# A change to a kernel

A Trainium2 kernel in raw Bass. Each change is traced through the code before it is run; then its result is given, and at the end why.

## The inputs

From the reference program:

~~~python
kernel_name = 'mk_seq_preln_d2_jaxref_r8_de47d8'
~~~

The reference program's inputs, by name, type and shape:

~~~text
L0_attn_x: float32 [32, 256, 128]
L0_attn_Wa: float32 [128, 128]
L0_attn_Wx: float32 [128, 128]
L0_attn_ba: float32 [128]
L0_attn_bx: float32 [128]
L0_attn_Lam: float32 [128]
L0_ffn_router_w: float32 [128, 14]
L0_ffn_w1: float32 [14, 128, 256]
L0_ffn_b1: float32 [14, 256]
L0_ffn_w2: float32 [14, 256, 128]
L0_ffn_b2: float32 [14, 128]
L1_attn_in_proj_w: float32 [800, 128]
L1_attn_conv_w: float32 [512, 1, 4]
L1_attn_conv_b: float32 [512]
L1_attn_dt_bias: float32 [32]
L1_attn_A_log: float32 [32]
L1_attn_D: float32 [32]
L1_attn_norm_w: float32 [256]
L1_attn_out_proj_w: float32 [128, 256]
L1_ffn_norm_scale: float32 [128]
L1_ffn_gate_w: float32 [128, 8]
L1_ffn_gate_b: float32 [8]
L1_ffn_mlp1_w: float32 [8, 128, 512]
L1_ffn_mlp1_b: float32 [8, 512]
L1_ffn_mlp2_w: float32 [8, 256, 128]
L1_ffn_mlp2_b: float32 [8, 128]
~~~

## The kernel

This version passes the check below. Parts that the changes do not touch are left out, as marked.

~~~python
from contextlib import ExitStack
import concourse.bass as bass
from concourse import mybir
F32 = mybir.dt.float32
BF16 = mybir.dt.bfloat16
I32 = mybir.dt.int32
ALU = mybir.AluOpType
ACT = mybir.ActivationFunctionType
AX = mybir.AxisListType
P = 128
D = 128
SEQ = 256
NB = 32
NT = NB * SEQ // P
# ... lines 15 to 20 left out
NH, HD, ST, DI = 32, 8, 128, 256
Q = 64
NC = SEQ // Q
CONV = DI + 2 * ST
# ... lines 25 to 38 left out
def early(j, n):
    return isinstance(j, int) and j < n
def pipeline(eng, n, stages, depth=2, at_turn=None):
    last = max(lag for lag, _ in stages)
    first = -(-(last + depth) // depth) * depth
    def step(turn, u, t=None):
        for lag, stage in stages:
            if t is None or 0 <= t - lag < n:
                stage((turn * depth) + (u - lag), (u - lag) % depth, turn + (u - lag) // depth)
# ... lines 48 to 61 left out
def timeline(pieces):
    return [(int(at // 8), piece) for at, piece in sorted(pieces, key=lambda x: x[0] % 8)]
def setup(nc, m, d):
    with ExitStack() as ctx:
# ... lines 66 to 74 left out
        def _(e):
# ... lines 76 to 85 left out
            dm(m.hv[0:NH, 0:1], col(d.L1_attn_dt_bias))
            dm(m.hv[0:NH, 1:2], col(d.L1_attn_A_log))
# ... lines 88 to 92 left out
            dm(m.Dh[:], d.L1_attn_D.rearrange("(o h) -> o h", o=1).broadcast_to([P, NH]))
# ... lines 94 to 97 left out
            dm(m.b2a[:], d.L0_ffn_b2.rearrange("(o e) f -> o e f", o=1).broadcast_to([P, E0, D]))
# ... lines 99 to 102 left out
        def _(e):
# ... lines 104 to 116 left out
            for b in range(2):
                c(e.memset(m.rh[:, b, :], 0.0))
                for r in range(3):
                    v = m.rh[32 * r:32 * r + 32, b, :].rearrange("p (h l) -> p h l", l=Q)
                    c(e.affine_select(out=v, in_=v, compare_op=ALU.not_equal, fill=-1.0, base=0,
                                      pattern=[[-1, NH], [0, Q]], channel_multiplier=1))
# ... lines 123 to 140 left out
            c(e.memset(m.cst[:, 0:1], -0.5 * LN8))
            c(e.memset(m.cst[:, 1:2], 0.25))
            c(e.memset(m.cst[:, 2:3], 1.0))
            c(e.memset(m.cst[:, 3:4], 0.0))
# ... lines 145 to 148 left out
        def _(e):
# ... lines 150 to 155 left out
            c(e.activation(m.hv[0:NH, 2:3], m.hv[0:NH, 1:2], ACT.Exp))
            c(e.mul(m.hv[0:NH, 3:4], m.hv[0:NH, 2:3], -1.0))
# ... lines 158 to 160 left out
        def _(e):
# ... lines 162 to 167 left out
        def _(e):
# ... lines 169 to 178 left out
def rglru(nc, m, d):
    W = TPS * P
    with ExitStack() as ctx:
        sb = lambda n, s: ctx.enter_context(nc.sbuf_tensor("r_" + n, s, F32))
        ps = lambda n: ctx.enter_context(nc.psum_tensor("r_" + n, [P, 512], F32))
        sem = lambda n: m.sem("r_" + n)
        xn, hn = sb("xn", [P, 2, TPS, D]), sb("hn", [P, 2, TPS, D])
        xnT, hT = sb("xnT", [P, 4, W]), sb("hT", [P, 2, W])
        tr, ti, ex, at, sq, rt, gi, bt, yf = (sb(n, [P, 2, W]) for n in
            ("tr", "ti", "ex", "at", "sq", "rt", "gi", "bt", "yf"))
# ... lines 189 to 192 left out
        (s_mva, s_xn, s_xT, s_xnT, s_gates, s_tr, s_ti, s_ex, s_at, s_sq, s_rt, s_gi, s_y, s_yT, s_x1, s_mvb, s_hn,
         s_hT, s_hTs, s_log, s_lgd, s_hst0, s_hst1, c_st, c_rs, c_rs2, c_bt) = (sem(n) for n in
            ("mva", "xn", "xT", "xnT", "gates", "tr", "ti", "ex", "at", "sq", "rt", "gi", "y", "yT", "x1", "mvb",
             "hn", "hT", "hTs", "log", "lgd", "hst0", "hst1", "cst", "crs", "crs2", "cbt"))
# ... lines 197 to 200 left out
        def _(e):
# ... lines 202 to 225 left out
            def decay(j, b, q):
                e.wait_ge(s_ex, j + 1)
                e.tensor_scalar(at[:, b, :], ex[:, b, :], m.vec[:, 4:5], 1.0, ALU.mult, ALU.min).then_inc(s_at, 1)
                e.wait_ge(s_at, j + 1)
                e.tensor_tensor(sq[:, b, :], at[:, b, :], at[:, b, :], ALU.mult).then_inc(s_sq, 1)
# ... lines 231 to 233 left out
            def scan(j, b, q):
# ... lines 235 to 238 left out
                for g in range(2):
                    v = slice(g * SEQ, (g + 1) * SEQ)
                    ins = e.tensor_tensor_scan(yf[:, b, v], at[:, b, v], bt[:, b, v], 0.0, ALU.mult, ALU.add)
# ... lines 242 to 254 left out
            def logits(j, b, q):
                e.wait_ge(s_log, j + 1)
                e.tensor_copy(m.lg0[:, bass.ds(j * TPS, TPS), :],
# ... lines 258 to 260 left out
        def _(e):
# ... lines 262 to 273 left out
        def _(e):
# ... lines 275 to 283 left out
        def _(e):
            def turn_x(j, b, q):
# ... lines 286 to 305 left out
            def turn_h(j, b, q):
# ... lines 307 to 312 left out
            def logits(j, b, q):
# ... lines 314 to 316 left out
                for t in range(TPS):
                    ins = e.matmul(pL[:, t * E0:(t + 1) * E0], hT[:, b, t * P:(t + 1) * P], m.Wr[:], start=True, stop=True)
                ins.then_inc(s_log, 1)
            pipeline(e, NS1, [(3, turn_y), (1, gates), (4, turn_h), (4, logits), (0, turn_x)])
        @block.scalar
        def _(e):
# ... lines 323 to 327 left out
            def tanhs(j, b, q):
                e.wait_ge(s_gates, j + 1)
                e.activation(tr[:, b, :], pR[:], ACT.Tanh, bias=m.vec[:, 5:6], scale=0.5).then_inc(s_tr, 1)
                e.activation(ti[:, b, :], pI[:], ACT.Tanh, bias=m.vec[:, 6:7], scale=0.5).then_inc(s_ti, 1)
                e.wait_ge(s_tr, j + 1)
                e.activation(ex[:, b, :], tr[:, b, :], ACT.Exp, bias=m.cst[:, 0:1], scale=-0.5 * LN8).then_inc(s_ex, 1)
            def root(j, b, q):
                e.wait_ge(s_sq, j + 1)
                e.activation(rt[:, b, :], sq[:, b, :], ACT.Sqrt, bias=m.cst[:, 1:2], scale=-0.25).then_inc(s_rt, 1)
            def ht(j, b, q):
                e.wait_ge(s_hT, j + 1)
                e.copy(hT[:, b, :], pH[:]).then_inc(s_hTs, 1)
            pipeline(e, NS1, [(2, root), (1, tanhs), (4, ht), (0, xnt)])
def route(nc, m, d, layer):
    E, K, NJ = ((E0, 1, NJ0), (E1, 2, NJ1))[layer]
    lg = (m.lg0, m.lg1)[layer]
    with ExitStack() as ctx:
        sb = lambda n, s, t=F32: ctx.enter_context(nc.sbuf_tensor(f"o{layer}_" + n, s, t))
        sem = lambda n: m.sem(f"o{layer}_" + n)
        G = E * NT
        oh = [sb(f"oh{k}", [P, E, NT]) for k in range(K)]
        oha = sb("oha", [P, E, NT], BF16)
        tmp, tmp2, tot, inc, at0 = (sb(n, [P, E, NT]) for n in ("tmp", "tmp2", "tot", "inc", "at0"))
# ... lines 351 to 354 left out
        n, nt_, tc, off = sb("n", [P, E]), sb("nt", [P, E]), sb("tc", [P, E]), sb("off", [P, E])
        ni = sb("ni", [P, E], I32)
        te = sb("te", [1, NJ, E])
        tef = sb("tef", [1, NJ])
        mb, ma = sb("mb", [P, 4, P]), sb("ma", [P, 4, NJ])
        half = E // 2
# ... lines 361 to 365 left out
        lgv = lg[:].rearrange("p t k -> p k t")
        bc_t = lambda a: a.unsqueeze(1).broadcast_to([P, E, NT])
        bc_e = lambda a: a.unsqueeze(2).broadcast_to([P, E, NT])
        @block.vector
        def _(e):
# ... lines 371 to 373 left out
            for k in range(K):
                c(e.tensor_reduce(mx[:, k, :], cur.rearrange("p k t -> p t k"), AX.X, ALU.max))
                c(e.tensor_tensor(tmp[:], cur, bc_t(mx[:, k, :]), ALU.is_equal))
                c(e.tensor_scalar(tmp2[:], bc_e(m.ioc[:, 0:E]), 64.0, None, ALU.subtract))
# ... lines 378 to 411 left out
            c(e.tensor_tensor(n[:, 1:E], off[:, 1:E], off[:, 0:E - 1], ALU.subtract))
# ... lines 413 to 415 left out
            c(e.tensor_tensor_scan(tc[:], tmp2[:, 0, 0:E], nt_[:], 0.0, ALU.mult, ALU.add))
# ... lines 417 to 434 left out
            c(e.tensor_tensor(te[:], m.ioc[0:1, 0:NJ].unsqueeze(2).broadcast_to([1, NJ, E]),
                              tc[0:1, :].unsqueeze(1).broadcast_to([1, NJ, E]), ALU.is_ge))
            c(e.tensor_reduce(tef[:], te[:], AX.X, ALU.add))
            c(e.tensor_scalar((m.ex0, m.ex1)[layer][:, 8:8 + NJ], tef[:], float(E - 1), None, ALU.min))
# ... lines 439 to 458 left out
        def _(e):
            e.wait_ge(s_oh, 2)
            v = tmp[:] if K == 1 else mx[:, 1, :]
            e.activation(v, v, ACT.Exp).then_inc(s_ex, 1)
        @block.tensor
        def _(e):
# ... lines 465 to 482 left out
def experts(nc, m, d, layer):
    E, NJ, F = ((E0, NJ0, F0), (E1, NJ1, F1))[layer]
    hd, ys = ((m.h0, m.y0), (m.h1, m.y1))[layer]
# ... lines 486 to 488 left out
    with ExitStack() as ctx:
        sb = lambda n, f, t=F32: ctx.enter_context(nc.sbuf_tensor(f"e{layer}_" + n, [P, R, f], t))
        ps = lambda n: ctx.enter_context(nc.psum_tensor(f"e{layer}_" + n, [P, 2, 512], F32))
        sem = lambda n: m.sem(f"e{layer}_" + n)
        ix, xs, xT = sb("ix", 1, I32), sb("xs", D), sb("xT", D)
        hb, hh, hT = sb("hb", F), sb("hh", 256), sb("hT", 256)
        g, sg, ln, gl = (sb(n, 256) for n in ("g", "sg", "ln", "gl"))
        yo = sb("yo", D)
        pX, pH, pT, pY = ps("pX"), ps("pH"), ps("pT"), ps("pY")
        s_xTp, s_xT, s_h, s_hb, s_hh, s_hTp, s_hT, s_y, s_yo, s_gm, s_sg, s_ln, s_gl, s_ix = (
            sem(n) for n in ("xTp", "xT", "h", "hb", "hh", "hTp", "hT", "y", "yo", "gm", "sg", "ln", "gl", "ix"))
# ... lines 500 to 503 left out
        def expert_registers(e):
            regs = [e.alloc_register(f"expert{layer}_{i}") for i in range(2 * R)]
            def load(turn):
                e.load(regs, ex[0:1, bass.ds(turn * R, 2 * R)])
            def expert(b, lag):
                u = (b + lag) % R
                return e.snap(regs[2 * R + u - lag], min_val=0, max_val=E - 1)
            return load, expert
        @block.gpsimd
        def _(e):
            def index(j, b, q):
                if not early(j, R):
                    e.wait_ge(s_gat[b], q * 16)
                alone(e, m)
                e.tensor_copy(ix[:, b, :], src[:, bass.ds(j, 1)]).then_inc(s_ix, 1)
            def gather(j, b, q):
# ... lines 520 to 523 left out
                e.indirect_dma_start(xs[:, b, :], None, hd, bass.IndirectOffsetOnAxis(ap=ix[:, b, :], axis=0)).then_inc(s_gat[b], 16)
# ... lines 525 to 530 left out
            pipeline(e, NJ, [(1, gather), (0, index)] + [(6, swiglu)] * layer, R)
        @block.tensor
        def _(e):
            load_experts, expert = expert_registers(e)
            def turn_x(j, b, q):
# ... lines 536 to 538 left out
                e.transpose(pX[:, b % 2, 0:P], xs[:, b, :], m.ident[:]).then_inc(s_xTp, 1)
# ... lines 540 to 545 left out
            def turn_h(j, b, q):
# ... lines 547 to 552 left out
            def down(j, b, q):
# ... lines 554 to 557 left out
                for c in range(2):
                    ins = e.matmul(pY[:, b % 2, 0:P], hT[:, b, c * P:(c + 1) * P],
                                   w2[:, bass.ds(r * 2 + c, 1), :].rearrange("p o f -> p (o f)"), start=c == 0, stop=c == 1)
                ins.then_inc(s_y, 1)
            pipeline(e, NJ, [(7, turn_h), (3, turn_x), (DOWN, down), (UP, up)], R, load_experts)
        @block.scalar
        def _(e):
# ... lines 565 to 569 left out
            def act(j, b, q):
# ... lines 571 to 575 left out
                else:
# ... lines 577 to 579 left out
                    e.activation(sg[:, b, :], g[:, b, :], ACT.Sigmoid, scale=1.702).then_inc(s_sg, 1)
            def ht(j, b, q):
# ... lines 582 to 584 left out
                e.copy(hT[:, b, :], pT[:, b % 2, 0:256]).then_inc(s_hT, 1)
            pipeline(e, NJ, [(7, ht), (3, xt), (5, act)], R)
        @block.vector
        def _(e):
# ... lines 589 to 604 left out
                e.wait_ge(s_gm, j + 1)
                e.wait_ge(s_ln, j + 1)
                e.scalar_tensor_tensor(out=gl[:, b, :], in0=ln[:, b, :], scalar=1.0, in1=g[:, b, :],
                                       op0=ALU.add, op1=ALU.mult).then_inc(s_gl, 1)
            def bias2(j, b, q):
                r = expert(b, DOWN)
                e.wait_ge(s_y, j + 1)
                if not early(j, R):
                    e.wait_ge(s_sto[b], q * 16)
                e.tensor_tensor(yo[:, b, :], pY[:, b % 2, 0:P], b2[:, bass.ds(r, 1), :].rearrange("p o f -> p (o f)"), ALU.add).then_inc(s_yo, 1)
            pipeline(e, NJ, [(DOWN, bias2)] + [(5, glu)] * layer + [(UP, bias1)] + [(UP, clip)] * layer, R, load_experts)
        @block.sync
        def _(e):
            def store(j, b, q):
                e.wait_ge(s_yo, j + 1)
                e.dma_start(ys[bass.ds(j * P, P), :], yo[:, b, :]).then_inc(s_sto[b], 16)
            pipeline(e, NJ, [(0, store)], R)
            for b in range(R):
                e.wait_ge(s_sto[b], 16 * (NJ // R))
def mamba(nc, m, d):
    with ExitStack() as ctx:
        sb = lambda n, s, t=F32: ctx.enter_context(nc.sbuf_tensor("m_" + n, s, t))
        sem = lambda n: m.sem("m_" + n)
        yg, un, uT = sb("yg", [P, 2, 2, D]), sb("un", [P, 2, 2, D]), sb("uT", [P, 2, SEQ])
# ... lines 629 to 635 stand in the diff
        ew, dtt = sb("ew", [P, 2, 2, 4, NH]), sb("dtt", [P, 2, 2, NH])
        xs, xd, sz = (sb(n, [P, 2, 2, DI]) for n in ("xs", "xd", "sz"))
# ... lines 638 to 647 stand in the diff
        k = {n: sem(n) for n in (
            "x2", "mva", "cst", "rs", "un", "uT_p", "uT", "conv_p", "dt_p", "z_p", "xp", "acc0", "acc", "xc", "sz",
            "dtr", "dtc", "sp", "dtv", "hmv", "hm", "acs", "p", "q", "lp", "rows", "argd", "arg", "E", "M", "D", "O",
            "t1", "xd0", "xd", "Y", "gt", "ss", "rr", "gT_p", "gT", "out", "x3", "mvc", "cst3", "rs3", "v", "h1",
            "hT_p", "hT", "gate", "lg", "x4", "hm_p", "ew", "xT_p", "cb_p", "xs", "cbs", "xdt", "xm", "xoff", "x23",
            "cbm", "idx", "yg", "dA", "rows0", "rows1", "w")}
        s_st = [sem("st0"), sem("st1")]
        block = ctx.enter_context(nc.Block())
        USES = {0: [(2, "ew"), (1, "uT"), (1, "acc0a")], 1: [(2, "acc0"), (5, "hT"), (4, "gT"), (2, "xs")],
                2: [(3, "t1"), (2, "sz"), (2, "cbs")], 3: [(5, "lg"), (1, "dtr"), (4, "x3")]}
        k["acc0a"] = sem("acc0a")
        def bank_free(e, n, me, j):
            uses = USES[n]
            at = [u[1] for u in uses].index(me)
            lag = uses[at][0]
            for back in range(1, len(uses) * 12):
                i = at - back
                other, name = uses[i % len(uses)]
                jj = j + (lag - other) + i // len(uses)
                if isinstance(j, int):
                    if jj < 0:
                        if i // len(uses) < -8:
                            return
                        continue
                    if jj >= NB:
                        continue
                e.wait_ge(k[name], jj + 1)
                return
        def tiles(j, n=2):
            return m.X[:, bass.ds(j * 2, n), :]
        row = lambda a: a.rearrange("p c d -> p (c d)")
        @block.sync
        def _(e):
            e.dma_start(m.w1b, d.L1_ffn_mlp1_w.rearrange("e p f -> p e f")).then_inc(k["w"], 16)
            e.dma_start(m.b1b, d.L1_ffn_mlp1_b.rearrange("(o e) f -> o e f", o=1).broadcast_to([P, E1, F1])).then_inc(k["w"], 16)
            e.dma_start(m.w2b, d.L1_ffn_mlp2_w.rearrange("e (c p) f -> p (e c) f", p=P)).then_inc(k["w"], 16)
            e.dma_start(m.b2b, d.L1_ffn_mlp2_b.rearrange("(o e) f -> o e f", o=1).broadcast_to([P, E1, D])).then_inc(k["w"], 16)
            for b in range(2):
                e.dma_start(m.junk[0:1, 4 + b:5 + b], d.x[0:1, b:b + 1]).then_inc(s_st[b], 16)
            def rows(t):
                def piece(j, b, q):
                    e.wait_ge(k["lp"], j + 1)
                    alone(e, m)
# ... lines 691 to 698 left out
            def store(j, b, q):
                e.wait_ge(k["h1"], j * 2 + 2)
                e.dma_start(m.h1d[bass.ds(j * SEQ, SEQ), :].rearrange("(c p) f -> p c f", p=P), h1[:, b]).then_inc(s_st[b], 16)
# ... lines 702 to 706 left out
        def _(e):
            def project_dt(j, b, q):
                e.wait_ge(k["uT"], j + 1)
                bank_free(e, 3, "dtr", j)
                e.matmul(bank[3][0:NH, 0:SEQ], m.WinT[:, 768:800], uT[:, b, :], start=True, stop=True).then_inc(k["dt_p"], 1)
            def project_conv(h):
                def piece(j, b, q):
                    bank_free(e, h, ("acc0a", "acc0")[h], j)
                    for c in range(2):
                        w = 256 + (2 * h + c) * P
                        ins = e.matmul(bank[h][:, c * SEQ:(c + 1) * SEQ], m.WinT[:, w:w + P], uT[:, b, :], start=True, stop=True)
                    ins.then_inc(k["conv_p"], 1)
                return piece
            def turn_u(j, b, q):
                e.wait_ge(k["un"], j * 2 + 2)
                bank_free(e, 0, "uT", j)
                for t in range(2):
                    ins = e.transpose(bank[0][:, t * P:(t + 1) * P], un[:, b, t, :], m.ident[:])
                ins.then_inc(k["uT_p"], 1)
            def exponents(u):
                def piece(j, b, q):
                    t = u // 4
                    if u % 4 == 0:
                        e.wait_ge(k[f"rows{t}"], j * 32 + 32)
                    if not (early(j, 1) and u < 2):
                        e.wait_ge(k["E"], j * 8 + (u - 1))
                    e.matmul(pArg[:, u % 2, :], m.lp[0:102, b, t * P:(t + 1) * P],
                             m.rh[0:102, t, (u % 4) * 512:(u % 4 + 1) * 512], start=True, stop=True).then_inc(k["arg"], 1)
                return piece
            def diagonal(u):
                def piece(j, b, q):
                    t = u // 4
                    e.wait_ge(k["M"], j * 8 + (u + 1))
                    if u == 0:
                        e.wait_ge(k["xm"], j * 2 + 2)
                    if u % 4 == 0 and not early(j, 1):
# ... lines 743 to 749 stand in the diff
            def off_diagonal(j, b, q):
                e.wait_ge(k["x23"], j + 1)
                e.wait_ge(k["xoff"], j + 1)
                e.wait_ge(k["cbs"], j + 1)
                bank_free(e, 2, "t1", j)
                alone(e, m)
                O = bank[2]
                e.matmul(O[Q:P, 0:DI], cbs[0:Q, b, Q:P], x1[:, b, :], start=True, stop=True)
                e.matmul(O[0:Q, DI:2 * DI], cbs[:, b, P:P + Q], x23[:, b, 0, :], start=True, stop=True)
                e.matmul(O[Q:P, DI:2 * DI], cbs[:, b, P + Q:2 * P], x23[:, b, 1, :], start=True, stop=False, skip_group_check=True)
                e.matmul(O[Q:P, DI:2 * DI], cbs[0:Q, b, 2 * P + Q:3 * P], x3b[:, b, :], start=False, stop=True,
                         skip_group_check=True).then_inc(k["O"], 1)
            def turn_decays(j, b, q):
                e.wait_ge(k["hm"], j + 1)
                e.wait_ge(k["dtv"], j + 1)
                bank_free(e, 0, "ew", j)
                for t in range(2):
                    e.transpose(bank[0][:, t * P:(t + 1) * P], m.hm[:, b, t * P:(t + 1) * P], m.ident[:])
                for t in range(2):
                    ins = e.transpose(bank[0][:, 2 * P + t * NH:2 * P + (t + 1) * NH], dt[:, b, t * P:(t + 1) * P], m.ident[0:NH, 0:NH])
                ins.then_inc(k["hm_p"], 1)
            def project_z(j, b, q):
                bank_free(e, 2, "sz", j)
                for t in range(2):
                    ins = e.matmul(bank[2][:, t * DI:(t + 1) * DI], uT[:, b, t * P:(t + 1) * P], m.WinT[:, 0:DI], start=True, stop=True)
                ins.then_inc(k["z_p"], 1)
            def turn_x(j, b, q):
                e.wait_ge(k["xc"], j + 1)
                bank_free(e, 1, "xs", j)
                for t in range(2):
                    for c in range(2):
                        ins = e.transpose(bank[1][:, t * DI + c * P:t * DI + (c + 1) * P], xc[:, c, t * P:(t + 1) * P], m.ident[:])
                ins.then_inc(k["xT_p"], 1)
            def product_bc(j, b, q):
                bank_free(e, 2, "cbs", j)
                e.matmul(bank[2][:, 0:SEQ], xc[:, 2, 0:P], xc[:, 3, :], start=True, stop=True)
                e.matmul(bank[2][:, SEQ:SEQ + P], xc[:, 2, P:SEQ], xc[:, 3, P:SEQ], start=True, stop=True).then_inc(k["cb_p"], 1)
            def turn_gated(j, b, q):
                e.wait_ge(k["gt"], j * 2 + 2)
                bank_free(e, 1, "gT", j)
                for c in range(2):
                    for t in range(2):
                        ins = e.transpose(bank[1][:, c * SEQ + t * P:c * SEQ + (t + 1) * P], gt[:, b, t, c * P:(c + 1) * P], m.ident[:])
                ins.then_inc(k["gT_p"], 1)
            def project_out(j, b, q):
                e.wait_ge(k["gT"], j + 1)
                bank_free(e, 3, "x3", j)
                for t in range(2):
                    for c in range(2):
                        ins = e.matmul(bank[3][:, t * P:(t + 1) * P], gT[:, c * SEQ + t * P:c * SEQ + (t + 1) * P],
                                       m.WoT[:, c, :], start=c == 0, stop=c == 1)
                ins.then_inc(k["out"], 1)
            def turn_h(j, b, q):
                e.wait_ge(k["h1"], j * 2 + 2)
                bank_free(e, 1, "hT", j)
                for t in range(2):
                    ins = e.transpose(bank[1][:, t * P:(t + 1) * P], h1[:, b, t, :], m.ident[:])
                ins.then_inc(k["hT_p"], 1)
            def gate(j, b, q):
                e.wait_ge(k["hT"], j + 1)
                bank_free(e, 3, "lg", j)
                for t in range(2):
# ... lines 812 to 819 stand in the diff
        @block.scalar
        def _(e):
            e.preload_act_table_set("natural_log_exp_and_others")
            def softplus(j, b, q):
                e.wait_ge(k["dt_p"], j + 1)
                if not early(j, 1):
                    e.wait_ge(k["sp"], j)
                e.activation(dtr[:], bank[3][0:NH, 0:SEQ], ACT.Identity, bias=m.hv[0:NH, 0:1], scale=1.0).then_inc(k["dtr"], 1)
# ... lines 828 to 838 stand in the diff
                        e.wait_ge(k["acc"], j * 4 - 4)
                    if not early(j, 1):
                        e.wait_ge(k["xc"], j)
                    e.wait_ge(k["conv_p"], j * 2 + (h + 1))
                    e.copy(m.xp[:, b, 2 * h:2 * h + 2, 3:3 + SEQ], bank[h][:].rearrange("p (c l) -> p c l", c=2)).then_inc(k["xp"], 1)
                    for c in range(2):
                        ch = 2 * h + c
                        ins = e.activation(acc[:, ch, :], bank[h][:, c * SEQ:(c + 1) * SEQ], ACT.Identity,
                                           bias=m.cb[:, ch:ch + 1], scale=m.cw[:, ch, 3:4])
                    ins.then_inc(k[("acc0a", "acc0")[h]], 1)
                return piece
            def part0(j, b, q):
                e.wait_ge(k["acs"], j + 1)
                if not early(j, 2):
                    e.wait_ge(k["arg"], j * 8 - 8)
                    e.wait_ge(k["rows0"], j * 32 - 32)
                    e.wait_ge(k["rows1"], j * 32 - 32)
                e.copy(m.lp[0:32, b, :], acs[:, b, :]).then_inc(k["p"], 1)
            def part1(j, b, q):
                e.wait_ge(k["q"], j * 2 + 1)
                e.copy(pm[:], p1[:]).then_inc(k["p"], 1)
                e.wait_ge(k["p"], j * 3 + 2)
                e.copy(m.lp[32:64, b, :], pm[:])
            def part2(j, b, q):
# ... lines 863 to 865 left out
                e.copy(m.junka[0:1, 0:1], m.cst[0:1, 0:1]).then_inc(k["lp"], 1)
            def keep_uT(j, b, q):
# ... lines 868 to 870 left out
                e.copy(uT[:, b, :], bank[0][:, 0:SEQ]).then_inc(k["uT"], 1)
            def decay(u):
                def piece(j, b, q):
                    e.wait_ge(k["arg"], j * 8 + (u + 1))
                    if not (early(j, 1) and u < 2):
                        e.wait_ge(k["M"], j * 8 + (u - 1))
                    e.activation(E[:, u % 2, :], pArg[:, u % 2, :], ACT.Exp).then_inc(k["E"], 1)
                return piece
            def boundary_decays(j, b, q):
                e.wait_ge(k["hm_p"], j + 1)
                if not early(j, 2):
                    e.wait_ge(k["t1"], j - 1)
# ... lines 883 to 885 left out
                e.activation(ew[:, b].rearrange("p t k h -> p (t k h)"), bank[0][:, 0:2 * P], ACT.Exp)
                e.copy(dtt[:, b].rearrange("p t h -> p (t h)"), bank[0][:, 2 * P:2 * P + 2 * NH]).then_inc(k["ew"], 1)
            def silu(j, b, q):
# ... lines 889 to 893 left out
                if not early(j, 2):
                    e.wait_ge(k["gt"], j * 2 - 2)
                e.activation(sz[:, b].rearrange("p t f -> p (t f)"), bank[2][:], ACT.Silu).then_inc(k["sz"], 1)
                e.preload_act_table_set("natural_log_exp_and_others")
            def keep_x(j, b, q):
                e.wait_ge(k["xT_p"], j + 1)
                if not early(j, 2):
                    e.wait_ge(k["xd0"], j - 1)
                    e.wait_ge(k["xdt"], j - 1)
                e.copy(xs[:, b].rearrange("p t f -> p (t f)"), bank[1][:]).then_inc(k["xs"], 1)
            def keep_bc(j, b, q):
                e.wait_ge(k["cb_p"], j + 1)
                if not early(j, 2):
                    e.wait_ge(k["O"], j - 1)
                    e.wait_ge(k["cbm"], j * 4 - 4)
                e.copy(cbs[:, b, :], bank[2][:, 0:384]).then_inc(k["cbs"], 1)
            def spread_x(j, b, q):
                e.wait_ge(k["xdt"], j + 1)
                if not early(j, 2):
                    e.wait_ge(k["D"], j * 8 - 8)
                for c in range(2):
                    o = m.xm[c * Q:(c + 1) * Q, b].rearrange("p t (h c e) -> p (t h) c e", c=2, e=HD)[:, :, c, :]
                    e.copy(o, xdt[c * Q:(c + 1) * Q].rearrange("p t (h e) -> p (t h) e", e=HD)).then_inc(k["xm"], 1)
            def square_sum(t):
                def piece(j, b, q):
                    e.wait_ge(k["gt"], j * 2 + (t + 1))
                    if not early(j, 2):
# ... lines 921 to 927 stand in the diff
                if not early(j, 1):
                    e.wait_ge(k["out"], j)
                e.copy(gT[:], bank[1][:]).then_inc(k["gT"], 1)
            def scale_h(j, b, q):
                e.wait_ge(k["rs3"], j * 6 + 6)
                e.wait_ge(k["v"], j * 2 + 2)
                e.wait_ge(s_st[b], q * 16 + 16)
                if not early(j, 2):
                    e.wait_ge(k["hT_p"], j - 1)
                for t in range(2):
                    e.mul(h1[:, b, t, :], v[:, b, t, :], rsc[:, b, 5, t:t + 1]).then_inc(k["h1"], 1)
            def keep_hT(j, b, q):
                e.wait_ge(k["hT_p"], j + 1)
                if not early(j, 1):
# ... lines 942 to 952 stand in the diff
                if not early(j, 2):
                    e.wait_ge(k["hm_p"], j - 1)
                    e.wait_ge(k["q"], j * 2 - 2)
                e.wait_ge(k["dtr"], j + 1)
                e.tensor_scalar(dmx[:], dtr[:], 0.0, None, ALU.max).then_inc(k["sp"], 1)
                e.wait_ge(k["sp"], j + 1)
                e.wait_ge(k["dtc"], j * 3 + 3)
                e.tensor_tensor(dt[:, b, :], dmx[:], dln[:], ALU.add).then_inc(k["dtv"], 1)
                e.wait_ge(k["dtv"], j + 1)
                e.tensor_scalar(dA[:], dt[:, b, :], m.hv[0:NH, 3:4], None, ALU.mult).then_inc(k["dA"], 1)
                e.wait_ge(k["dA"], j + 1)
                e.tensor_tensor_scan(acs[:, b, :], m.rst[0:NH, :], dA[:], 0.0, ALU.mult, ALU.add).then_inc(k["acs"], 1)
            def boundary_sums(j, b, q):
                e.wait_ge(k["acs"], j + 1)
                c = Chain(e, k["hmv"], 8, j)
                a = acs[:, b, :].rearrange("h (c l) -> h c l", l=Q)
                total = lambda g: acs[:, b, g * Q + Q - 1:g * Q + Q]
                c(e.tensor_tensor(nr[:].rearrange("h (c l) -> h c l", l=Q), a[:, :, Q - 1:Q].broadcast_to([NH, NC, Q]), a, ALU.subtract))
                c(e.tensor_scalar(r2[:, 0:Q], nr[:, 0:Q], total(1), None, ALU.add))
                c(e.tensor_copy(r2[:, Q:2 * Q], nr[:, Q:2 * Q]))
                c(e.tensor_copy(m.hm[0:32, b, :], acs[:, b, :]))
                c(e.tensor_copy(m.hm[32:64, b, :], nr[:]))
                c(e.tensor_copy(m.hm[64:96, b, 0:2 * Q], r2[:]))
                c(e.tensor_scalar(m.hm[96:128, b, 0:2 * Q], r2[:], total(2), None, ALU.add))
                c(e.tensor_copy(m.hm[96:128, b, 2 * Q:3 * Q], nr[:, 2 * Q:3 * Q]))
                e.tensor_copy(m.junkv[0:1, 0:1], m.cst[0:1, 0:1]).then_inc(k["hm"], 1)
            def taps(*steps):
                def piece(j, b, q):
                    for h, tap in steps:
                        for ch in (2 * h, 2 * h + 1):
                            if tap == 0:
                                e.wait_ge(k["xp"], j * 2 + (h + 1))
                                e.wait_ge(k[("acc0a", "acc0")[h]], j + 1)
                            else:
                                e.wait_ge(k["cst"], j * 8 + (4 * h + 2 * (tap - 1) + ch % 2 + 1))
                            ins = e.scalar_tensor_tensor(out=acc[:, ch, :], in0=m.xp[:, b, ch, tap:tap + SEQ],
                                                         scalar=m.cw[:, ch, tap:tap + 1], in1=acc[:, ch, :],
                                                         op0=ALU.mult, op1=ALU.add)
                            ins.then_inc(k["cst"] if tap < 2 else k["acc"], 1)
# ... lines 992 to 994 left out
                for t in range(2):
                    x = m.X[:, bass.ds(j * 2 + t, 1), :].rearrange("p c d -> p (c d)")
                    e.scalar_tensor_tensor(out=x, in0=yg[:, b, t, :], scalar=m.wt0[:, bass.ds(j * 2 + t, 1)], in1=x,
                                           op0=ALU.mult, op1=ALU.add).then_inc(k["x2"], 1)
                e.wait_ge(k["x2"], j * 2 + 2)
                if not early(j, 2):
                    e.wait_ge(k["un"], j * 2 - 2)
                alone(e, m)
                for t in range(2):
                    e.bn_stats(sta[:, b, t, :], m.X[:, bass.ds(j * 2 + t, 1), :].rearrange("p c d -> p (c d)")).then_inc(k["mva"], 1)
                e.wait_ge(k["mva"], j * 4 + 2)
                alone(e, m)
                for t in range(2):
                    e.bn_aggr(mva[:, b, t, :], sta[:, b, t, :]).then_inc(k["mva"], 1)
            def norm_u(j, b, q):
                e.wait_ge(k["rs"], j * 2 + 2)
                if not early(j, 2):
                    e.wait_ge(k["uT_p"], j - 1)
                for t in range(2):
                    e.tensor_scalar(un[:, b, t, :], m.X[:, bass.ds(j * 2 + t, 1), :].rearrange("p c d -> p (c d)"),
                                    mva[:, b, t, 0:1], rsa[:, b, 1, t:t + 1], ALU.subtract, ALU.mult).then_inc(k["un"], 1)
            def masked(u):
                def piece(j, b, q):
# ... lines 1018 to 1026 stand in the diff
                return piece
            def far(j, b, q):
                e.wait_ge(k["O"], j + 1)
                if not early(j, 1):
                    e.wait_ge(k["xd"], j * 2)
                dec = lambda p0, p1_, t: ew[p0:p1_, b, t, 0, :].unsqueeze(2).broadcast_to([p1_ - p0, NH, HD])
                hv = lambda a: a.rearrange("p (h e) -> p h e", e=HD)
                e.tensor_tensor(hv(t1[Q:P, 0, :]), hv(bank[2][Q:P, 0:DI]), dec(Q, P, 0), ALU.mult)
                e.tensor_tensor(hv(t1[:, 1, :]), hv(bank[2][:, DI:2 * DI]), dec(0, P, 1), ALU.mult).then_inc(k["t1"], 1)
            def own(t):
                def piece(j, b, q):
                    e.wait_ge(k["D"], j * 8 + 4 * (t + 1))
                    e.wait_ge(k["xd"], j * 2 + (t + 1))
                    if not early(j, 1):
                        e.wait_ge(k["gt"], j * 2 + (t - 1))
                    for a in range(2):
                        for c in range(2):
                            o = y[c * Q:(c + 1) * Q, t].rearrange("p (h a e) -> p h a e", a=2, e=HD)[:, :, a, :]
                            i1 = xd[c * Q:(c + 1) * Q, b, t].rearrange("p (h a e) -> p h a e", a=2, e=HD)[:, :, a, :]
                            i0 = pD[a * Q:(a + 1) * Q, t].rearrange("p (h a c e) -> p h a c e", a=2, c=2, e=HD)[:, :, a, c, :]
                            e.tensor_tensor(o, i0, i1, ALU.add).then_inc(k["Y"], 1)
                return piece
            def times_dt(j, b, q):
                e.wait_ge(k["xs"], j + 1)
                e.wait_ge(k["ew"], j + 1)
# ... lines 1052 to 1054 left out
                e.tensor_tensor(xdt[:].rearrange("p t (h e) -> p (t h) e", e=HD), xs[:, b].rearrange("p t (h e) -> p (t h) e", e=HD),
                                dtt[:, b].rearrange("p t h -> p (t h)").unsqueeze(2).broadcast_to([P, 2 * NH, HD]), ALU.mult).then_inc(k["xdt"], 1)
            def times_decays(j, b, q):
# ... lines 1058 to 1060 left out
                e.tensor_tensor(x23[:, b].rearrange("p i (h e) -> p i h e", e=HD),
                                xdt[:, 0, :].rearrange("p (h e) -> p h e", e=HD).unsqueeze(1).broadcast_to([P, 2, NH, HD]),
                                ew[:, b, 0, 2:4, :].unsqueeze(3).broadcast_to([P, 2, NH, HD]), ALU.mult).then_inc(k["x23"], 1)
            def residual(j, b, q):
                e.wait_ge(k["out"], j + 1)
                e.wait_ge(k["rr"], j * 2 + 2)
                for t in range(2):
                    x = m.X[:, bass.ds(j * 2 + t, 1), :].rearrange("p c d -> p (c d)")
                    ins = e.scalar_tensor_tensor(out=x, in0=bank[3][:, t * P:(t + 1) * P], scalar=rr[:, b, 1, t:t + 1], in1=x,
                                                 op0=ALU.mult, op1=ALU.add)
                ins.then_inc(k["x3"], 1)
                e.wait_ge(k["x3"], j + 1)
# ... lines 1073 to 1081 left out
            def normalise(j, b, q):
                e.wait_ge(k["rs3"], j * 6 + 6)
                if not early(j, 2):
                    e.wait_ge(k["h1"], j * 2 - 2)
# ... lines 1086 to 1091 left out
            def gate_logits(j, b, q):
                e.wait_ge(k["gate"], j + 1)
                e.tensor_tensor(m.lg1[:, bass.ds(j * 2, 2), :], bank[3][:, 0:2 * E1].rearrange("p (t k) -> p t k", t=2),
                                m.gb[:].unsqueeze(1).broadcast_to([P, 2, E1]), ALU.add).then_inc(k["lg"], 1)
# ... lines 1096 to 1102 left out
            e.tensor_scalar(m.w1b, m.w1b, m.vec[:, 3:4], None, ALU.mult).then_inc(k["lg"], 1)
        @block.gpsimd
        def _(e):
# ... lines 1106 to 1131 left out
            def times_D(j, b, q):
                e.wait_ge(k["xs"], j + 1)
# ... lines 1134 to 1136 left out
                e.tensor_tensor(hv(xd[:, b]), hv(xs[:, b]), m.Dh[:].unsqueeze(1).unsqueeze(3).broadcast_to([P, 2, NH, HD]), ALU.mult).then_inc(k["xd0"], 1)
            def add_far(j, b, q):
                e.wait_ge(k["t1"], j + 1)
                e.wait_ge(k["xd0"], j + 1)
                fetched(j)
                e.tensor_tensor(xd[Q:P, b, 0, :], xd[Q:P, b, 0, :], t1[Q:P, 0, :], ALU.add).then_inc(k["xd"], 1)
                e.wait_ge(k["xd"], j * 2 + 1)
                e.tensor_tensor(xd[:, b, 1, :], xd[:, b, 1, :], t1[:, 1, :], ALU.add).then_inc(k["xd"], 1)
            def gated(t):
                def piece(j, b, q):
                    e.wait_ge(k["Y"], j * 8 + 4 * (t + 1))
                    e.wait_ge(k["sz"], j + 1)
                    if not early(j, 2):
                        e.wait_ge(k["gT_p"], j - 1)
                        e.wait_ge(k["ss"], j * 2 - 2)
                    e.tensor_tensor(gt[:, b, t], y[:, t], sz[:, b, t], ALU.mult).then_inc(k["gt"], 1)
                return piece
            def chunk_decays(j, b, q):
# ... lines 1155 to 1158 left out
                w = lambda t, i: ew[0:Q, b, t, i, :].unsqueeze(2).broadcast_to([Q, NH, HD])
# ... lines 1160 to 1163 left out
            def causal_bc(j, b, q):
                e.wait_ge(k["cbs"], j + 1)
                fetched(j)
                if not early(j, 2):
                    e.wait_ge(k["M"], j * 8 - 8)
                for t in range(2):
                    for g in range(2):
                        r = slice(g * Q, (g + 1) * Q)
                        e.tensor_tensor(cbm[r, b, t, :], cbs[r, b, t * 2 * P + g * Q:t * 2 * P + (g + 1) * Q], m.causal[r, :], ALU.mult).then_inc(k["cbm"], 1)
                        e.wait_ge(k["cbm"], j * 4 + (t * 2 + g + 1))
            def rstd_gated(j, b, q):
                e.wait_ge(k["ss"], j * 2 + 2)
                if not early(j, 2):
                    e.wait_ge(k["x3"], j - 1)
                alone(e, m)
                c = Chain(e, k["rr"], 2, j, m)
                c(e.tensor_scalar(rr[:, b, 0, :], ss[:, b, :], 1.0 / DI, EPS, ALU.mult, ALU.add))
                c(e.tensor_tensor(rr[:, b, 1, :], rr[:, b, 0, :], m.mhalf[:, 0:2], ALU.pow))
            def rstd_h(j, b, q):
                e.wait_ge(k["mvc"], j * 4 + 4)
                if not early(j, 2):
                    e.wait_ge(k["h1"], j * 2 - 2)
# ... lines 1186 to 1198 left out
def combine(nc, m, out):
    with ExitStack() as ctx:
        yg = ctx.enter_context(nc.sbuf_tensor("c_yg", [P, 4, 2, D], F32))
        ix = ctx.enter_context(nc.sbuf_tensor("c_ix", [P, 4, 2], I32))
# ... lines 1203 to 1207 left out
        def _(e):
# ... lines 1209 to 1224 left out
        def _(e):
# ... lines 1226 to 1236 left out
        def _(e):
# ... lines 1238 to 1244 left out
def build(nc, d, out):
    m = Memory()
    with ExitStack() as ctx:
        sb = lambda n, s, t=F32: ctx.enter_context(nc.sbuf_tensor(n, s, t))
# ... lines 1249 to 1258 left out
        m.X = sb("X", [P, NT, D])
        m.s_aside = {x.engine: ctx.enter_context(nc.semaphore(f"aside{i}"))
                     for i, x in enumerate((nc.vector, nc.gpsimd, nc.tensor, nc.sync))}
        m.Wa, m.Wx = sb("Wa", [P, D]), sb("Wx", [P, D])
# ... lines 1263 to 1265 left out
        m.cw, m.cb, m.Dh = sb("cw", [P, 4, 4]), sb("cb", [P, 4]), sb("Dh", [P, NH])
        m.WinT, m.WoT = sb("WinT", [P, 800]), sb("WoT", [P, 2, D])
        m.ident, m.ones = sb("ident", [P, P]), sb("ones", [P, P])
        m.onesb, m.before = sb("onesb", [P, P], BF16), sb("before", [P, P], BF16)
        m.causal, m.ioc = sb("causal", [P, Q]), sb("ioc", [P, NJ1])
        m.idp1, m.mhalf, m.cst = sb("idp1", [P, NT]), sb("mhalf", [P, 4]), sb("cst", [P, 4])
        m.rst = sb("rst", [P, SEQ])
        m.rh, m.lp = sb("rh", [P, 2, 2048], BF16), sb("lp", [P, 2, SEQ], BF16)
        m.hm, m.xm, m.xp = sb("hm", [P, 2, SEQ]), sb("xm", [P, 2, 2, 512]), sb("xp", [P, 2, 4, 3 + SEQ])
        m.junk, m.junka, m.junkv = sb("junk", [P, 8]), sb("junka", [P, 1]), sb("junkv", [P, 1])
        m.lg0, m.lg1 = sb("lg0", [P, NT, E0]), sb("lg1", [P, NT, E1])
# ... lines 1277 to 1283 left out
        m.w1a, m.b1a, m.w2a, m.b2a = cut(0, E0, F0), cut(3584, E0, F0), cut(7168, 2 * E0, D), cut(10752, E0, D)
        m.w1b, m.b1b, m.w2b, m.b2b = cut(0, E1, F1), cut(4096, E1, F1), cut(8192, 2 * E1, D), cut(10240, E1, D)
        dram = lambda n, r: nc.dram_tensor(n, (r, D), F32).ap()
        m.h0, m.y0 = dram("h0", NT * P), dram("y0", NJ0 * P)
        m.h1, m.y1 = dram("h1", NT * P), dram("y1", NJ1 * P)
        m.h1d = m.h1
# ... lines 1290 to 1297 left out
def kernel(**inputs):
# ... lines 1299 to 1303 left out
    for name, value in inputs.items():
        a = np.ascontiguousarray(value)
        if name == "L0_attn_x":
            a = a.reshape(NB * SEQ, D)
# ... lines 1308 to 1310 left out
    out = nc.dram_tensor("out_dram", (NB * SEQ, D), F32, kind="ExternalOutput").ap()
    build(nc, d, out)
    r = run(nc, [arrays], core_ids=[0])
    return r.results[0]["out_dram"].reshape(NB, SEQ, D)
~~~

## The check

Each version is built for the chip and then run in the instruction-level simulator with its race detector on. The run must end, and the outputs must be finite and agree with the reference within bounds. A version can fail by a data race, a semaphore race, a deadlock, NaN or inf, wrong values, a read of memory that it has not written, or a refusal by the build. The simulator fills memory that was never written with NaN and refuses most reads of bytes that still belong to an earlier tile.

## Change 1, to the kernel above

~~~diff
--- before.py
+++ after.py
@@ -629,7 +629,7 @@
         sta, mva, rsa = sb("sta", [P, 2, 2, 6]), sb("mva", [P, 2, 2, 2]), sb("rsa", [P, 2, 2, 2])
         stc, mvc, rsc = sb("stc", [P, 2, 2, 6]), sb("mvc", [P, 2, 2, 2]), sb("rsc", [P, 2, 6, 2])
         acc, xc = sb("acc", [P, 4, SEQ]), sb("xc", [P, 4, SEQ])
-        dtr, dab, dex, dln, dmx = (sb(n, [NH, SEQ]) for n in ("dtr", "dab", "dex", "dln", "dmx"))
+        dtr, dab, dln, dmx = (sb(n, [NH, SEQ]) for n in ("dtr", "dab", "dln", "dmx"))
         dt, dA, acs = sb("dt", [NH, 2, SEQ]), sb("dA", [NH, SEQ]), sb("acs", [NH, 2, SEQ])
         nr, r2 = sb("nr", [NH, SEQ]), sb("r2", [NH, 2 * Q])
         p1, p2, pm = sb("p1", [NH, SEQ]), sb("p2", [NH, SEQ]), sb("pm", [NH, SEQ], BF16)
@@ -638,10 +638,13 @@
         xdt = sb("xdt", [P, 2, DI])
         cbs, cbm = sb("cbs", [P, 2, 384]), sb("cbm", [P, 2, 2, Q])
         x1, x23, x3b = sb("x1", [Q, 2, DI]), sb("x23", [P, 2, 2, DI]), sb("x3b", [Q, 2, DI])
-        E, M = sb("E", [P, 2, 512]), sb("M", [P, 2, 512])
+        E, M = sb("E", [P, 2, 512]), sb("M", [P, 4, 512])
         t1, y, gt, gT = sb("t1", [P, 2, DI]), sb("y", [P, 2, DI]), sb("gt", [P, 2, 2, DI]), sb("gT", [P, 512])
-        sqj, ss, rr = sb("sqj", [P, DI]), sb("ss", [P, 2, 2]), sb("rr", [P, 2, 2, 2])
-        v, h1, hT = sb("v", [P, 2, 2, D]), sb("h1", [P, 2, 2, D]), sb("hT", [P, SEQ])
+        ss, rr = sb("ss", [P, 2, 2]), sb("rr", [P, 2, 2, 2])
+        h1, hT = sb("h1", [P, 2, 2, D]), sb("hT", [P, SEQ])
+        done_with = m.lg0[:].rearrange("p t k -> p (t k)")
+        v = done_with[:, 0:4 * D].rearrange("p (b t f) -> p b t f", b=2, t=2)
+        sqj = done_with[:, 4 * D:4 * D + DI]
         bank = [ctx.enter_context(nc.psum_tensor(f"m_b{k}", [P, 512], F32)) for k in range(4)]
         pArg = ctx.enter_context(nc.psum_tensor("m_arg", [P, 2, 512], F32))
         pD = ctx.enter_context(nc.psum_tensor("m_D", [P, 2, 512], F32))
@@ -743,7 +746,7 @@
                         e.wait_ge(k["Y"], j * 8 + 4 * (t - 1))
                     for i in range(4):
                         hp = (u % 4) * 4 + i
-                        ins = e.matmul(pD[:, t, hp * 32:hp * 32 + 32], M[:, u % 2, i * P:(i + 1) * P],
+                        ins = e.matmul(pD[:, t, hp * 32:hp * 32 + 32], M[:, u % 4, i * P:(i + 1) * P],
                                        m.xm[:, b, t, hp * 32:hp * 32 + 32], start=True, stop=True)
                     ins.then_inc(k["D"], 1)
                 return piece
@@ -812,8 +815,8 @@
                     ins = e.matmul(bank[3][:, t * E1:(t + 1) * E1], hT[:, t * P:(t + 1) * P], m.Gw[:], start=True, stop=True)
                 ins.then_inc(k["gate"], 1)
             pipeline(e, NB, timeline(
-                [(14.0, turn_u), (15.0, project_dt), (15.2, project_conv(0)), (16.5, project_conv(1)), (18.5, turn_decays),
-                 (21.5, project_z), (23.0, turn_x), (23.1, product_bc), (25.8, off_diagonal)]
+                [(14.0, turn_u), (15.4, project_dt), (15.5, project_conv(0)), (16.5, project_conv(1)), (18.5, turn_decays),
+                 (20.2, project_z), (23.0, turn_x), (23.1, product_bc), (25.8, off_diagonal)]
                 + [(24.5 + u + 0.01 * (u < 2), exponents(u)) for u in range(8)]
                 + [(26.9 + u, diagonal(u)) for u in range(8)]
                 + [(38.0, turn_gated), (39.2, project_out), (44.0, turn_h), (45.0, gate)]))
@@ -828,11 +831,11 @@
                 e.wait_ge(k["dtr"], j + 1)
                 e.activation(dab[:], dtr[:], ACT.Abs).then_inc(k["dtc"], 1)
                 e.wait_ge(k["dtc"], j * 3 + 1)
-                e.activation(dex[:], dab[:], ACT.Exp, scale=-1.0).then_inc(k["dtc"], 1)
+                e.activation(dab[:], dab[:], ACT.Exp, scale=-1.0).then_inc(k["dtc"], 1)
                 e.wait_ge(k["dtc"], j * 3 + 2)
                 if not early(j, 1):
                     e.wait_ge(k["dtv"], j)
-                e.activation(dln[:], dex[:], ACT.Ln, bias=m.cst[0:NH, 2:3], scale=1.0).then_inc(k["dtc"], 1)
+                e.activation(dln[:], dab[:], ACT.Ln, bias=m.cst[0:NH, 2:3], scale=1.0).then_inc(k["dtc"], 1)
             def conv_input(h):
                 def piece(j, b, q):
                     if not early(j, 2):
@@ -921,7 +924,7 @@
                         e.wait_ge(k["rr"], j * 2 - 2)
                     if not (early(j, 1) and t == 0):
                         e.wait_ge(k["ss"], j * 2 + t)
-                    e.activation(sqj[:], gt[:, b, t, :], ACT.Square, accum_out=ss[:, b, t:t + 1]).then_inc(k["ss"], 1)
+                    e.activation(sqj, gt[:, b, t, :], ACT.Square, accum_out=ss[:, b, t:t + 1]).then_inc(k["ss"], 1)
                 return piece
             def keep_gT(j, b, q):
                 e.wait_ge(k["gT_p"], j + 1)
@@ -942,11 +945,11 @@
                     e.wait_ge(k["gate"], j)
                 e.copy(hT[:], bank[1][:, 0:SEQ]).then_inc(k["hT"], 1)
             pipeline(e, NB, timeline(
-                [(14.2, keep_uT), (15.3, softplus), (16.05, conv_input(0)), (17.1, conv_input(1)),
-                 (18.2, part0), (19.2, part1), (20.2, part2), (19.1, boundary_decays), (22.3, silu), (23.3, keep_x),
+                [(15.1, keep_uT), (15.7, softplus), (16.05, conv_input(0)), (17.1, conv_input(1)),
+                 (18.2, part0), (19.2, part1), (20.2, part2), (19.1, boundary_decays), (22.05, silu), (23.3, keep_x),
                  (23.6, keep_bc), (25.0, spread_x)]
                 + [(26.0 + u, decay(u)) for u in range(8)]
-                + [(33.05, square_sum(0)), (37.6, square_sum(1)), (38.4, keep_gT), (43.05, scale_h), (44.3, keep_hT)]))
+                + [(33.05, square_sum(0)), (37.6, square_sum(1)), (38.1, keep_gT), (43.05, scale_h), (44.3, keep_hT)]))
         @block.vector
         def _(e):
             def running_sums(j, b, q):
@@ -1018,9 +1021,9 @@
                     e.wait_ge(k["E"], j * 8 + (u + 1))
                     if u == 0:
                         e.wait_ge(k["cbm"], j * 4 + 4)
-                    if not (early(j, 1) and u < 2):
-                        e.wait_ge(k["D"], j * 8 + (u - 1))
-                    e.scalar_tensor_tensor(out=M[:, u % 2, :].rearrange("p (h l) -> p h l", l=Q),
+                    if not (early(j, 1) and u < 4):
+                        e.wait_ge(k["D"], j * 8 + (u - 3))
+                    e.scalar_tensor_tensor(out=M[:, u % 4, :].rearrange("p (h l) -> p h l", l=Q),
                                            in0=E[:, u % 2, :].rearrange("p (h l) -> p h l", l=Q), scalar=1.0,
                                            in1=cbm[:, b, u // 4, :].unsqueeze(1).broadcast_to([P, 8, Q]),
                                            op0=ALU.min, op1=ALU.mult).then_inc(k["M"], 1)
~~~

### Trace

1. The diff, hunk by hunk.
 - `dex` is dropped from the [NH, SEQ] tensors.
 - `M` grows from 2 to 4 slots. `sqj` and `v` stop being tensors and become views of `m.lg0` through `done_with`.
 - `diagonal` reads `M[:, u % 4, ...]`.
 - PE timeline: `project_dt` 15.0 to 15.4, `project_conv(0)` 15.2 to 15.5, `project_z` 21.5 to 20.2.
 - `softplus` runs Exp in place in `dab`, and Ln reads `dab`.
 - `square_sum` writes the view `sqj`.
 - ACT timeline: `keep_uT` 14.2 to 15.1, `softplus` 15.3 to 15.7, `silu` 22.3 to 22.05, `keep_gT` 38.4 to 38.1.
 - `masked` writes `M[:, u % 4]` and waits for D at `j * 8 + (u - 3)` when not among the first four.

2. Space. Per partition, `M` adds 2*512*4 = 4096 bytes. `dex` gives back 1024, `sqj` 1024 and `v` 2048, together 4096. The sum does not move.

3. Do the views fit in `m.lg0`? `m.w1a` at 0 and `m.b1a` at 3584 bound E0*F0 by 3584. `m.w2a` spans 7168 to 10752, so 2*E0*128 = 3584 and E0 = 14 if the cuts are packed. Then `lg0` holds 64*14 = 896 floats. `v` takes 0 to 511 and `sqj` 512 to 767, so both fit without overlap. The printed reader of `lg0` is `lgv` in `route` for layer 0. The printed mamba code writes `m.lg1`, not `lg0`. How the phases are separated is in left-out lines. `normalise` writes `v` before `scale_h` reads it, behind `k["v"]`; its body is left out.

4. `dab` in place. Exp waits `dtc >= j*3+1`, after Abs. Ln waits `j*3+2`, after Exp. Can Abs of item j overwrite `dab` while Ln of item j-1 reads it? `part0(j-1)` is at 18.2, lag 2 phase 2.2, so it stands in turn j+1. `softplus(j)` is at 15.7, lag 1 phase 7.7, later in turn j+1. `part0(j-1)` waits `acs >= j`, and `running_sums` reaches `acs` only after `dtc >= 3j`. Ln(j-1) has therefore completed, and that closes it.

5. `M` with four slots. At u = 5 of item 0, slot 1 was last read by `diagonal(1)`, whose increment makes D = 2. The wait is 0*8 + 5 - 3 = 2. At item 1, u = 0, slot 0 was last read by item 0's `diagonal(4)`, making D = 5, and the wait is 8 - 3 = 5. `E` still has two slots, and `decay` still waits `M >= j*8+u-1`, the count after `masked(u-2)`. All agree.

6. PE timeline. `timeline` sorts by `at % 8` and gives lag `at // 8`; `step` calls stages in that order. The new order within one turn, lag in brackets, exponents and diagonals omitted: 0.5 conv(1) [2], 1.8 off_diagonal [3], 2.5 turn_decays [2], 4.0 turn_h [5], 4.2 project_z [2], 5.0 gate [5], 6.0 turn_u [1], 6.0 turn_gated [4], 7.0 turn_x [2], 7.1 product_bc [2], 7.2 project_out [4], 7.4 project_dt [1], 7.5 conv(0) [1].
 `bank_free` relies on `USES` listing each bank's users in that order, and `USES` is not in the diff, so each bank has to be compared.

7. Bank 0: list ew, uT, acc0a; order 2.5, 6.0, 7.5. Agrees. Bank 1: list acc0, hT, gT, xs; order 0.5, 4.0, 6.0, 7.0. Agrees. Bank 2: list t1, sz, cbs; order 1.8, 4.2, 7.1. Agrees, so moving `project_z` keeps its place.

8. Bank 3: the list is `[(5, "lg"), (1, "dtr"), (4, "x3")]`, meaning gate, then project_dt, then project_out. The old phases were 5.0, 7.0, 7.2. The new ones are gate 5.0, project_out 7.2, project_dt 7.4. The last two have changed places while the list has not.
 What does `project_out` then wait for? `bank_free(e, 3, "x3", j)`: at = 2, lag = 4, back = 1, i = 1, other = 1, name "dtr", jj = j + (4 - 1) + 0 = j + 3. It emits `e.wait_ge(k["dtr"], j + 4)`.

9. By hand for item 0, in turn 4. `project_out(0)` waits `gT >= 1`, then `dtr >= 4`, since jj = 3 is neither negative nor past NB. The fourth `dtr` increment comes from `softplus(3)`, which waits `k["dt_p"] >= 4`. The fourth `dt_p` increment is on the matmul of `project_dt(3)`, lag 1, hence also turn 4, at phase 7.4. That is after `project_out(0)` at 7.2 in the same PE stream. By turn 4's phase 7.2, `project_dt` has been issued for items 0, 1 and 2 only, so `dt_p` is at most 3 and `dtr` at most 3.
 The Trainium skill says each engine has its own instruction stream and that MATMULs start and complete in program order; only LDWEIGHTS is pulled ahead. So `project_dt(3)` cannot pass the waiting `project_out(0)`.

10. Can anything else raise `dtr`? The only printed increment is the ACT.Identity line in `softplus`, one per item. Prologue unrolling does not help: left-out lines 48 to 61 drive the turns, but the order of stages inside `step` is printed. A middle turn has the same shape: item 12 of `project_out` in turn 16 needs `dtr >= 16`, from `project_dt(15)`, later in turn 16. The loop is PE on ACT on PE.

11. ACT moves: `keep_uT` 7.1 precedes `softplus` 7.7, and PE's dt at 7.4 waits on uT. `silu` 6.05 follows project_z at 4.2, and `keep_gT` 6.1 follows turn_gated at 6.0. They add no other cycle.

12. Weighing. The space, the `lg0` views, the in-place Exp and the M ring show no fault on the printed lines. The bank 3 swap makes PE wait in turn 4 for an increment that depends on a PE matmul behind it, on every schedule. The forecast is that the kernel stops in mamba at the first `project_out`, a deadlock.

Verdict before the run: it deadlocks (chance of passing: 3 in 100).

### Result

The version deadlocked.

~~~text
DeadlockException: Deadlock detected!
simulate(): machine quiescent with 21 timeline(s) still parked — deadlock:
  Core 0: PE waits for ACT, ACT waits for PE.
  The program has branches, so an instruction said to be still to come may never run.
  Core 0: PE is stuck at I-3666 (Matmult, kernel.py:802): m_dtr (Sem119) is 3 and must be >= 4. ACT I-4960 (Activation, kernel.py:830) would add 1, but comes 1 instruction after I-4959, where ACT is stuck; 6 more instructions would add to it.
  Core 0: ACT is stuck at I-4959 (EventSemaphore, just before kernel.py:830): m_dt_p (Sem112) is 3 and must be >= 4. PE I-3672 (Matmult, kernel.py:714) would add 1, but comes 5 instructions after I-3666, where PE is stuck; 6 more instructions would add to it.
  Core 0: DVE is stuck at I-6270 (EventSemaphore, just before kernel.py:1072): m_out (Sem145) is 0 and must be >= 1. PE I-3669 (Matmult, kernel.py:802) would add 1, but comes 3 instructions after I-3666, where PE is stuck; 9 more instructions would add to it.
  Core 0: PL is stuck at I-7842 (EventSemaphore, just before kernel.py:1193): m_mvc (Sem147) is 0 and must be >= 4. DVE I-6275 (BNStats, kernel.py:1080) would add 1, but comes 4 instructions after I-6270, where DVE is stuck
~~~

## Trying a fix

Step 8 found the fault and step 9 its loop. PE's `m_dtr` at 3 against 4 is `project_out(0)` waiting `dtr >= j + 4`; ACT's `m_dt_p` at 3 against 4 is `softplus(3)` waiting for `project_dt(3)`. The bank 3 list in `USES` must follow the new order.

~~~diff
--- before.py
+++ after.py
@@ -658,5 +658,5 @@
         block = ctx.enter_context(nc.Block())
         USES = {0: [(2, "ew"), (1, "uT"), (1, "acc0a")], 1: [(2, "acc0"), (5, "hT"), (4, "gT"), (2, "xs")],
-                2: [(3, "t1"), (2, "sz"), (2, "cbs")], 3: [(5, "lg"), (1, "dtr"), (4, "x3")]}
+                2: [(3, "t1"), (2, "sz"), (2, "cbs")], 3: [(5, "lg"), (4, "x3"), (1, "dtr")]}
         k["acc0a"] = sem("acc0a")
         def bank_free(e, n, me, j):
~~~

`project_out(0)` now waits `dtr >= 3`, `project_dt(3)` waits `x3 >= 1`, and `gate(0)` waits `dtr >= 4`, all from earlier PE work. The new edge needs `residual(0)` ahead of `running_sums(3)` on DVE; the message supports it, since DVE reached `out` without the fourth `dt_p`. The last items skip absent users correctly. A fault in the `lg0` views, which the deadlock could have hidden, is the remaining risk; success is clearly more likely. Chance of passing: 88 in 100.

The patched version passed the check.

The pass confirms that the bank 3 list in the new order removes the cycle; the patched version was not run on a chip. The patch cures the fault, adds no order beyond what bank reuse needs, and gives up no part of the change. The cause says the list "must follow the new order". That is one cure; giving `project_dt` a phase between 6.0, where `turn_u` stands, and 7.2 would also have made list and issue order agree. The other hunks passed only together.

## Why change 1 failed

A wait may not need an increment that depends on a later instruction of its own stream. The rule comes from the code, with the Trainium skill's program order of matmuls. `bank_free` is sure to keep it only while each `USES` list follows the order that `timeline` gives. Before the change, `project_dt` at phase 7.0 stood ahead of `project_out` at 7.2, as the list said. A chip would hang too.

The trace in hindsight. Steps 8 to 10 decided it, and they hold. Step 3 rested on packed cuts for E0 = 14 and left open how the phases are separated and the body of `normalise`, both left out. The failing run stopped before `scale_h`. The patched version leaves the `lg0` views, the in-place Exp and the four `M` slots untouched and passes, which settles those doubts for the simulator only.

To carry over. When a stage's time changes in a pipeline sorted by phase, recompute the issue order of every user of each buffer it shares, here a PSUM bank, and compare it with any hand-written order table that the waits are computed from.
